# A change to a kernel

A Trainium2 kernel in Tile. Each change is traced through the code before it is run; then its result is given, and at the end why.

## The kernel

This version passes the check below. Parts that the changes do not touch are left out, as marked.

~~~python
from contextlib import ExitStack
from itertools import chain
# ... lines 3 to 9 stand in the diff
BF16 = mybir.dt.bfloat16
F8 = mybir.dt.float8e4
AF = mybir.ActivationFunctionType
OP = mybir.AluOpType
AX = mybir.AxisListType
PSUM = bass.MemoryType.PSUM
P = 128
D = 512
KD = D // P
EPS = 1e-5
ALPHA = 0.2
KEEP = 64.0
NO = -128.0
RANGE = 32.0
STEP = 2.0 ** 68
@with_exitstack
def kernel_body(
    ctx: ExitStack,
    tc: tile.TileContext,
    x, adj,
    l0_w_nb, l0_b_nb, l0_w_line, l0_b_line,
    l1_w_self, l1_b_self, l1_w_nb, l1_b_nb, l1_w_comb, l1_b_comb,
    l2_w, l2_a,
    l3_w1, l3_a1, l3_wo, l3_ao, l3_lin1_w, l3_lin1_b, l3_lin2_w, l3_lin2_b,
    out,
):
    nc = tc.nc
    N = x.shape[0]
    NT = -(-N // P)
    FULL = N // P
    H, HO = l2_w.shape[0], l2_w.shape[2]
    HC = HO + 1
    FF = l3_lin1_w.shape[1]
    KF = FF // P
    def rows(t):
        return min(P, N - t * P)
    def bcast(vec, n):
        return bass.AP(tensor=vec.tensor, offset=vec.offset, ap=[[0, P], [1, n]])
    const = ctx.enter_context(tc.tile_pool(name="const", bufs=1))
    big = ctx.enter_context(tc.tile_pool(name="big", bufs=1))
    dram = ctx.enter_context(tc.tile_pool(name="dram", bufs=1, space=bass.MemoryType.DRAM))
    ident = const.tile([P, P], F32, name="ident")
    make_identity(nc, ident)
    identb = const.tile([P, P], BF16, name="identb")
    nc.vector.tensor_copy(identb, ident)
    G = 8
    ones = const.tile([P, P], F32, name="ones")
    nc.vector.memset(ones, 1.0)
    half = const.tile([P, 1], F32, name="half")
    nc.vector.memset(half, -0.5)
    iso = const.tile([P, NT], F32, name="iso")
# ... lines 61 to 68 stand in the diff
    nc.gpsimd.memset(maskT[:, NT - 1, :], 0.0)
    nc.gpsimd.memset(maskT[:, :, N:], 0.0)
    r0_dram = dram.tile([N, D], F32, name="r0_dram")
    x1_dram = dram.tile([N, D], F32, name="x1_dram")
    z1_dram = dram.tile([N, D], F32, name="z1_dram")
    x2_dram = dram.tile([N, D], F32, name="x2_dram")
    x3_dram = dram.tile([N, D], F32, name="x3_dram")
    o_dram = [dram.tile([N, D], F32, name=f"o_dram{i}") for i in range(2)]
    behind = []
    def pe(ins):
        for i in ins.ins if isinstance(ins.ins, tuple) else (ins.ins,):
            if behind:
                tc.add_manual_dep(i, behind[0], mybir.DependencyInfo(
                    mybir.DependencyClass.NoSync, mybir.DependencyReason.DATA), reason="order")
            behind[:] = [i.name]
    def as_it_comes(ins):
        return ins
    def layer_norm(pool, y, n, dst):
        st = pool.tile([P, 6], F32, name="ln_st")
        nc.vector.bn_stats(st[:n], y)
        mv = pool.tile([P, 2], F32, name="ln_mv")
        nc.vector.bn_aggr(mv[:n], st[:n])
        rs = pool.tile([P, 1], F32, name="ln_rs")
        nc.vector.tensor_scalar(rs[:n], mv[:n, 1:2], EPS, None, op0=OP.add)
        nc.gpsimd.tensor_tensor(rs[:n], rs[:n], half[:n], OP.pow)
        nc.vector.tensor_scalar(dst, y, mv[:n, 0:1], rs[:n], op0=OP.subtract, op1=OP.mult)
    def transposed(pool, psum, src, n, name, order=as_it_comes):
        ps = psum.tile([P, KD, P], F32, name="ps_tr")
        for k in range(KD):
            order(nc.tensor.transpose(ps[:, k, :n], src[:, k * P:(k + 1) * P], ident[:n, :n]))
# ... lines 99 to 107 stand in the diff
                pe(nc.tensor.transpose(ps[:, ko, :], wr[:, ko * P:(ko + 1) * P], ident))
            nc.vector.tensor_copy(dst[:, :, ki * P:(ki + 1) * P], ps)
    fast = ctx.enter_context(ExitStack())
    ahead = fast.enter_context(tc.tile_pool(name="ahead", bufs=2))
    def weight_tile():
        return ahead.tile([P, KD, 2, D // 2 + H], F32, name="w", bufs=1)
    def weight():
        return weight_tile().rearrange("p k a c -> p (k a c)")[:, :KD * D].rearrange("p (k c) -> p k c", k=KD)
    def early(first, n, make):
        made = {}
        def get(i, **how):
            for j in range(len(made), min(i + first + 1, n)):
                made[j] = make(j, **how)
            return made[i]
        return get
    def load_weight(dst, src, queue):
        queue.dma_start(dst, src.rearrange("(k p) c -> p k c", p=P))
    def fetched(src, t, n, pool=ahead, name="rows", bufs=None):
        x_ = pool.tile([P, D], F32, name=name, bufs=bufs or (3 if pool is ahead else None))
        nc.sync.dma_start(x_[:n], src[t * P:t * P + n, :])
        return x_[:n]
    def head_weights(dst, src, k):
        return dst.rearrange("p (h o) -> p h o", h=H), src[:, k * P:(k + 1) * P, :].rearrange("h p o -> p h o")
    def one_weight(dst, src, k):
        return dst, src[k * P:(k + 1) * P, :]
    def head_vectors(a):
        return [bass.AP(tensor=a.tensor, offset=a.offset + i * HO, ap=[[0, P], [2 * HO, H], [1, HO]]) for i in range(2)]
    def one_vector(a):
        return [bass.AP(tensor=a.tensor, offset=a.offset + i * D, ap=[[0, P], [D, 1], [1, D]]) for i in range(2)]
    atts = ((l2_w, head_weights, head_vectors(l2_a), H), (l3_w1, head_weights, head_vectors(l3_a1), H),
# ... lines 138 to 150 stand in the diff
        nc.gpsimd.memset(yH[:, NT - 1, :].bitcast(F32), 0.0)
        nc.gpsimd.memset(yL[:, NT - 1, :].bitcast(F32), 0.0)
        ps_tr = phase.enter_context(tc.tile_pool(name="ps_tr", bufs=2, space=PSUM))
        ps_mm = phase.enter_context(tc.tile_pool(name="ps_mm", bufs=1, space=PSUM))
        ps_a = phase.enter_context(tc.tile_pool(name="ps_a", bufs=4, space=PSUM))
        sums = lambda dtype=F32, shape=(P, D): ps_a.tile(list(shape), dtype, name="acc", tag="acc")
        sm = phase.enter_context(tc.tile_pool(name="l01", bufs=2))
        def bias(src):
            b = sm.tile([P, D], F32, name="bias", bufs=1)
            nc.scalar.dma_start(b, src)
            return b
        def keep_y(t, n, pm):
            nc.scalar.copy(yH[:n, t, :], pm[:n])
            return nc.vector.tensor_sub(yL[:n, t, :], pm[:n], yH[:n, t, :].bitcast(F32))
        def product(xT, n, w, which, order=as_it_comes):
            pm = ps_mm.tile([P, D], F32, name=f"pm{which}")
# ... lines 167 to 216 stand in the diff
                if t > 1:
                    lows[t] = keep_y(t, n, product(xTs(t), n, wnT, 0, order))
# ... lines 219 to 254 stand in the diff
                    r0 = fetched(r0_dram, t, n)
# ... lines 256 to 261 stand in the diff
                    yield
            wnb, wself = [], weight2
            acc = sm.tile([P, D], F32, name="u")
            bias1 = sm.tile([P, D], F32, name="bias1", bufs=1)
            def weights1():
                spare = st.tile([P, KD, D], F32, name="spare", tag="spare")
                first = weight()
                nc.sync.dma_start(bias1, bcast(l1_b_comb, D))
                for i, (w_in, b_in, wc, dst) in enumerate(((l1_w_self, l1_b_self, first, wself),
                                                           (l1_w_nb, l1_b_nb, spare, None))):
                    bc = sm.tile([P, KD], F32, name="bc")
                    with nc.allow_non_contiguous_dma(reason="512 numbers, once"):
                        nc.sync.dma_start(bc, b_in.rearrange("(k p) -> p k", p=P))
                    load_weight(wc, l1_w_comb[i * D:(i + 1) * D, :], nc.sync)
                    if i == 0:
                        yield
                    if dst is None:
                        dst = weight()
                        wnb.append(dst)
                    for m in range(KD):
                        xT = transposed(ahead, ps_tr, fetched(w_in, m, P), P, "xT")
                        yield
                        nc.scalar.copy(dst[:, m, :], product(xT, P, wc, 1))
                        if i == 0 and m == 0:
                            nc.vector.tensor_scalar(acc, wc[:, 0, :], bc[:, 0:1], None, op0=OP.mult)
                        else:
                            nc.vector.scalar_tensor_tensor(acc, wc[:, m, :], bc[:, m:m + 1], acc,
                                                           op0=OP.mult, op1=OP.add)
                        yield
                pm = ps_mm.tile([P, D], F32, name="pm1")
                nc.tensor.matmul(pm, ones, acc, start=True, stop=True)
                nc.vector.tensor_add(bias1, pm, bias1)
                yield
            def vectors():
                spare = st.tile([P, KD, D], F32, name="spare", tag="spare")
                steps = [(layer, i, k) for layer in range(len(atts)) for i in range(2) for k in range(KD)]
                def load(s):
                    layer, i, k = steps[s]
                    w_src, w_view, a_srcs, heads = atts[layer]
                    ab, wr = spare[:, s // KD % 2, :], spare[:, 2 + s % 2, :]
                    if k == 0:
                        nc.sync.dma_start(ab.rearrange("p (h o) -> p h o", h=heads), a_srcs[i])
                    nc.sync.dma_start(*w_view(wr, w_src, k))
                    return ab, wr
                nxt = load(0)
                yield
                for s, (layer, i, k) in enumerate(steps):
                    (ab, wr), nxt = nxt, load(s + 1) if s + 1 < len(steps) else None
                    heads = atts[layer][3]
                    nc.vector.tensor_mul(wr, wr, ab)
# ... lines 312 to 345 stand in the diff
            for t in range(NT):
# ... lines 347 to 352 stand in the diff
                u = sm.tile([P, D], F32, name="u")
                nc.vector.tensor_add(u[:n], pm[:n], bias1[:n])
                nc.gpsimd.dma_start(z1_dram[t * P:t * P + n, :], u[:n])
                next(todo, None)
        with ExitStack() as ph:
            st = ph.enter_context(tc.tile_pool(name="l1b", bufs=2))
            for t in range(NT):
                n = rows(t)
                x1 = fetched(x1_dram, t, n, st, "x1")
                z1 = fetched(z1_dram, t, n, st, "z1")
                pa = sums()
                for g0 in range(0, NT, G):
                    g1 = min(g0 + G, NT)
                    mf = st.tile([P, G, P], F32R, name="mf")
                    nc.scalar.copy(mf[:, :g1 - g0, :], maskT[:, g0:g1, t * P:(t + 1) * P])
                    for j in range(g0, g1):
                        for y in (yH, yL):
                            nc.tensor.matmul(pa, mf[:, j - g0, :], y[:, j, :],
                                             start=(j == 0 and y is yH), stop=(j == NT - 1 and y is yL))
                u = sm.tile([P, D], F32, name="u")
                nc.vector.scalar_tensor_tensor(u[:n], pa[:n], rdeg[:n, t:t + 1], z1, op0=OP.mult, op1=OP.add)
                nc.vector.scalar_tensor_tensor(u[:n], u[:n], 0.0, x1, op0=OP.max, op1=OP.add)
                layer_norm(sm, u[:n], n, u[:n])
                nc.gpsimd.dma_start(x2_dram[t * P:t * P + n, :], u[:n])
    late = fast.enter_context(tc.tile_pool(name="late", bufs=1))
    R2 = late.tile([P, NT, D], F32, name="R2")
    nc.gpsimd.memset(R2[:, NT - 1, :], 0.0)
    vcol = late.tile([P, NT + 2, H], F32, name="vcol")
    bcol = late.tile([P, NT, H], F32, name="bcol")
# ... lines 382 to 388 left out
    for g in range(4):
        rows_m = ident[:, 32 * g:32 * g + 3 * H].rearrange("p (h i) -> p h i", i=3)
        rows_c = ident[:, 32 * g:32 * g + 12].rearrange("p (k q i) -> p k q i", k=2, q=2)
        nc.vector.tensor_reduce(pick_m[:, g], rows_m, AX.X, OP.add)
        nc.vector.tensor_reduce(pick_c[:, g], rows_c, AX.X, OP.add)
# ... lines 394 to 398 left out
    nc.vector.tensor_scalar(rdeg, iso, 0.0, None, op0=OP.is_equal, op1=OP.add, accum_out=okc[:, 3:4])
    expected = float(P * NT * (3 * H + 1))
    def split(pool, dst, src):
        rest = pool.tile([P, NT, H], F32, name="rest", bufs=1)[:, :src.shape[1], :src.shape[2]]
        nc.vector.tensor_copy(dst[:, :, :, 0], src)
        nc.vector.tensor_sub(rest, src, dst[:, :, :, 0])
        nc.vector.tensor_copy(dst[:, :, :, 1], rest)
        nc.vector.tensor_sub(rest, rest, dst[:, :, :, 1])
        nc.vector.tensor_copy(dst[:, :, :, 2], rest)
    def project(name, source, layer, v_dram, cuts):
        w_src, w_view, _, heads = atts[layer]
        w = weight_tile()
        hh = max(heads // 2, 1)
        for k in range(KD):
            for a in range(2):
                src = (w_src[4 * a:4 * a + 4, k * P:(k + 1) * P, :].rearrange("h p o -> p h o") if heads > 1 else
                       w_src[k * P:(k + 1) * P, a * D // 2:(a + 1) * D // 2].rearrange("p (h o) -> p h o", h=1))
                nc.scalar.dma_start(w[:, k, a, :D // 2].rearrange("p (h o) -> p h o", h=hh), src)
        nc.gpsimd.tensor_copy(w[:, :, :, D // 2:D // 2 + heads], wa[:, layer, :, :, :heads])
        with ExitStack() as ph:
            sm = ph.enter_context(tc.tile_pool(name=f"{name}_s", bufs=2))
            ps_tr = ph.enter_context(tc.tile_pool(name=f"{name}_ptr", bufs=2, space=PSUM))
            ps_mm = ph.enter_context(tc.tile_pool(name=f"{name}_pmm", bufs=2, space=PSUM))
            ps_v = ph.enter_context(tc.tile_pool(name=f"{name}_pv", bufs=2, space=PSUM))
            width = max(z - a for a, z in cuts) * P
            xs = early(1, NT, lambda t: source(sm, t, rows(t)))
            xTs = early(0, NT, lambda t: transposed(ahead, ps_tr, xs(t), rows(t), "xT"))
            for t in range(NT):
                n = rows(t)
                xT = xTs(t)
                pm = [ps_mm.tile([P, D // 2 + H], F32, name=f"pm{a}") for a in range(2)]
                for k in range(KD):
                    for a in range(2):
                        nc.tensor.matmul(pm[a][:n, :D // 2 + heads], xT[:, k, :n], w[:, k, a, :D // 2 + heads],
                                         start=(k == 0), stop=(k == KD - 1))
# ... lines 434 to 436 left out
                nc.vector.tensor_copy(d, pm[1][:n, D // 2:D // 2 + heads])
                b = sm.tile([P, H], F32, name="b")
                nc.vector.tensor_scalar(b[:n, :heads], pm[0][:n, D // 2:D // 2 + heads], -RANGE, RANGE,
                                        op0=OP.max, op1=OP.min)
                nc.scalar.activation(ecol[:n, t, :heads], d, AF.Exp, scale=ALPHA)
                nc.scalar.activation(ucol[:n, t, :heads], d, AF.Exp, scale=1.0 - ALPHA)
                for a in range(2):
                    to, src = R2[:n, t, a * D // 2:(a + 1) * D // 2], pm[a][:n, :D // 2]
                    if heads > 1:
                        nc.vector.tensor_mul(to.rearrange("p (h o) -> p h o", h=hh),
                                             src.rearrange("p (h o) -> p h o", h=hh),
                                             ecol[:n, t, a * hh:(a + 1) * hh, None].to_broadcast([n, hh, HO]))
                    else:
                        nc.scalar.activation(to, src, AF.Copy, scale=ecol[:n, t, 0:1])
                if heads > 1:
                    nc.scalar.activation(vcol[:n, t, :], b[:n, :], AF.Exp, scale=ALPHA - 1.0)
                    nc.gpsimd.tensor_scalar(bcol[:n, t, :], ucol[:n, t, :], -STEP * (1.0 + 2.0 ** -22), None,
                                            op0=OP.mult)
                a, z = next(c for c in cuts if c[0] <= t < c[1])
                if t == a:
                    vrow = sm.tile([heads, width], F32, name="vrow", bufs=1)
                ps = ps_v.tile([P, P], F32, name="ps_v")
                nc.tensor.transpose(ps[:heads, :n], b[:n, :heads], ident[:n, :n])
                nc.scalar.activation(vrow[:, (t - a) * P:(t - a) * P + n], ps[:heads, :n], AF.Exp, scale=ALPHA - 1.0)
                if t == z - 1:
                    cols = slice(a * P, a * P + (z - 1 - a) * P + n)
                    nc.sync.dma_start(v_dram[:, cols], vrow[:, :cols.stop - cols.start])
                    if heads > 1:
# ... lines 465 to 467 left out
                        for k in range(2):
                            nc.vector.tensor_scalar(pairs_c[:, a:z, :, k, 6 * k:6 * k + 3], parts_m[:, a:z, k::2, :],
                                                    -1.0, None, op0=OP.mult)
# ... lines 471 to 477 left out
            nc.vector.tensor_scalar(sq, sq, RANGE * RANGE, None, op0=OP.is_le, op1=OP.add,
                                    accum_out=okc[:, layer:layer + 1])
    class Weights:
        def __init__(self, stack, name, blocks, v_dram):
            self.blocks, self.v_dram = blocks, v_dram
            self.W = max(self.width(b) for b in range(len(blocks)))
            self.pool = stack.enter_context(tc.tile_pool(name=f"{name}_att", bufs=2))
        def width(self, b):
            return sum(rows(t) for t in range(*self.blocks[b]))
        def load(self, b, h):
            c0, w = self.blocks[b][0] * P, self.width(b)
            v = self.pool.tile([P, self.W], F32, name="v_bc", bufs=3 if self.W > 512 else 2)
            nc.sync.dma_start(v[:, :w], self.v_dram[h, c0:c0 + w].partition_broadcast(P))
            return v
        def weights(self, b, h, j, v):
            c0, w = self.blocks[b][0] * P, self.width(b)
            e = self.pool.tile([P, self.W], F32, name="e", bufs=4)
            nc.vector.scalar_tensor_tensor(e[:, :w], v[:, :w], ucol[:, j, h:h + 1], maskT[:, j, c0:c0 + w],
                                           op0=OP.max, op1=OP.mult)
            return e
        def above(self, b, h, j, e):
            w = self.width(b)
            c = self.pool.tile([P, self.W], F8, name="c", bufs=11)
            nc.scalar.activation(c[:, :w], e[:, :w], AF.Sigmoid, bias=bcol[:, j, h:h + 1], scale=STEP, saturate=False)
            return c
    nb = 2
    cuts = [-((-NT * i) // nb) for i in range(nb + 1)]
    blocks = list(zip(cuts[:-1], cuts[1:]))
    def heads_attention(name, att, dst):
        with ExitStack() as ph:
            ps_o = ph.enter_context(tc.tile_pool(name=f"{name}_po", bufs=4, space=PSUM))
            ps_d = ph.enter_context(tc.tile_pool(name=f"{name}_pd", bufs=1, space=PSUM))
            ps_t = ph.enter_context(tc.tile_pool(name=f"{name}_pt", bufs=2, space=PSUM))
            sm = ph.enter_context(tc.tile_pool(name=f"{name}_sm", bufs=2))
# ... lines 512 to 519 left out
            def copied(p):
                dT = sm.tile([P, Q], F32, name="dT")
                nc.scalar.copy(dT, p[:, :Q])
                return dT
            def folded(dT, pick):
                m = pick.shape[1]
                ps = ps_t.tile([P, 512], F32, name="ps_t")
                for t in range(3):
                    pe(nc.tensor.matmul(ps[:, m * t:m * t + m], dT[:, t * P:(t + 1) * P], pick, start=True, stop=True))
                return ps[:, :3 * m].rearrange("p (t g c) -> p t g c", t=3, g=4)
            def masks(b, p):
                c00 = att.blocks[b][0] * P
                for j in range(NT):
                    for g, c0, c1 in groups(b):
                        pe(nc.tensor.matmul(p[32 * g:32 * g + 3 * H, :c1 - c0], parts_m[:, j].rearrange("p h i -> p (h i)"),
                                            maskT[:, j, c00 + c0:c00 + c1], start=(j == 0), stop=(j == NT - 1)))
                    if j % 4 == 3:
                        yield
                dT = copied(p)
                yield
                ps = folded(dT, pick_m.rearrange("p g h -> p (g h)"))
                yield
                nc.vector.tensor_copy(sums_m[b].rearrange("p (g t) h -> p t g h", g=4), ps)
            def divisors(b, p, pair):
                for j, hs, cs in pair:
                    for h, c in zip(hs, cs):
                        for g, c0, c1 in groups(b):
                            pe(nc.tensor.matmul(p[32 * g:32 * g + 12, :c1 - c0], parts_c[:, j, h, :], c[:, c0:c1],
                                                start=(j == 0 and h == hs[0]), stop=(j == NT - 1 and h == hs[1])))
            def finish(b, h0, p, pair, oT):
# ... lines 550 to 553 left out
                yield
                yield
                sums = folded(dT, pick_c.rearrange("p g k q -> p (g k q)")).rearrange("p t g (k q) -> p t g k q", k=2)
                yield
                full = min(t1, FULL) - t0
                rc = sm.tile([P, 12, 2], F32, name="rc")
                by = lambda x_: x_.rearrange("p (g t) k -> p t g k", g=4)
                def turned(a0):
                    ps = ps_t.tile([P, 512], F32, name="ps_t").rearrange("p (t c) -> p t c", c=P)
                    for t in range(a0, min(a0 + 4, nt)):
                        n = rows(t0 + t)
                        pe(nc.tensor.transpose(ps[:n, t - a0, :], oT[:, a0 // 4, (t - a0) * P:(t - a0) * P + n], ident))
                    return ps
                def divided(a0, ps):
                    a1 = min(a0 + 4, nt)
                    o = sm.tile([P, 4, P], F32, name="o", bufs=3)
                    for n, a, z in [(P, a0, min(a1, full)), (rows(NT - 1), max(a0, full), a1)]:
# ... lines 571 to 573 left out
                        nc.vector.tensor_mul(o[:n, a - a0:z - a0].rearrange("p t (k c) -> p t k c", k=2),
                                             ps[:n, a - a0:z - a0].rearrange("p t (k c) -> p t k c", k=2),
                                             rc[:n, a:z, :, None].to_broadcast([n, m, 2, HO]))
                        r0 = (t0 + a) * P
                        rows_ = dst[r0:r0 + (m - 1) * P + n, h0 * HO:(h0 + 2) * HO]
# ... lines 579 to 582 left out
                for a0 in range(0, nt, 4):
                    ps = turned(a0)
                    yield
                    if a0 == 0:
                        nc.vector.tensor_mul(by(rc), sums[:, :, :, :, 1], by(vcol[:, t0:t0 + 12, h0:h0 + 2]))
                        nc.vector.tensor_add(by(rc), by(rc), sums[:, :, :, :, 0])
                        nc.vector.tensor_add(rc, rc, sums_m[b][:, :, h0:h0 + 2])
                        nc.vector.tensor_scalar(rc, rc, 1e-30, None, op0=OP.max)
                        nc.vector.reciprocal(rc, rc)
                    divided(a0, ps)
                    yield
            sums_m = [sm.tile([P, 12, H], F32, name="sums_m") for b in range(len(att.blocks))]
            for _ in masks(0, pd[1]):
                pass
            todo = iter(())
            for r, (b, h0) in enumerate(runs):
                w = att.width(b)
                parts = [(c, min(c + 4 * P, w)) for c in range(0, w, 4 * P)]
                hs = (h0, h0 + 1)
                vs = [att.load(b, h) for h in hs]
                po = [ps_o.tile([P, 512], F32, name="po", tag="po") for _ in parts]
                pair = []
                for j in range(NT):
                    es = [att.weights(b, h, j, v) for h, v in zip(hs, vs)]
                    cs = [att.above(b, h, j, e) for h, e in zip(hs, es)]
                    for i, (c0, c1) in enumerate(parts):
                        for k, (h, e) in enumerate(zip(hs, es)):
                            pe(nc.tensor.matmul(po[i][HO * k:HO * k + HO, :c1 - c0], R2[:, j, h * HO:(h + 1) * HO],
                                                e[:, c0:c1], start=(j == 0), stop=(j == NT - 1)))
# ... lines 612 to 615 left out
                    next(todo, None)
                oT = sm.tile([P, 3, 512], F32, name="oT", bufs=1)
                for i, (c0, c1) in enumerate(parts):
                    nc.scalar.copy(oT[:, i, :c1 - c0], po[i][:, :c1 - c0])
                todo = finish(b, h0, pd[r % 2], pair, oT)
                if h0 == H - 4 and b + 1 < len(att.blocks):
                    todo = chain(todo, masks(b + 1, pd[r % 2]))
            for _ in todo:
                pass
    def elu(pool, dst, src, n, w):
        e = pool.tile([P, D], F32, name="spare", bufs=2)
        nc.vector.tensor_scalar(e[:n, :w], src, 0.0, None, op0=OP.min)
        nc.scalar.activation(e[:n, :w], e[:n, :w], AF.Exp)
        nc.vector.tensor_scalar(dst, src, 0.0, None, op0=OP.max)
        nc.vector.scalar_tensor_tensor(dst, e[:n, :w], -1.0, dst, op0=OP.add, op1=OP.add)
    def plain(sm, t, n):
        return fetched(x2_dram, t, n)
    def summed(sm, t, n):
        o, x2 = fetched(o_dram[0], t, n), fetched(x2_dram, t, n, late, "spare", 2)
# ... lines 635 to 642 left out
    class Last:
        def __init__(self, ph, tag, flat, pool=None):
            self.ps_l = ph.enter_context(tc.tile_pool(name=f"{tag}ps_l4", bufs=3 if pool else 2, space=PSUM))
            self.sm = sm = ph.enter_context(tc.tile_pool(name=f"{tag}sm4", bufs=2))
            self.pool = pool
            ends = (0, KD * FF, KD * FF + KF * D, KD * FF + KF * D + KD * 512)
            self.lin1, self.lin2, self.hT = (flat[:, a:b].rearrange("p (k f) -> p k f", k=k)
                                             for a, b, k in zip(ends[:-1], ends[1:], (KD, KF, KD)))
# ... lines 651 to 658 left out
        def finish(self, sums, den, w, t0, t1):
            sm, hT = self.sm, self.hT
            rc = sm.tile([P, 512], F32, name="rc", bufs=1)
            nc.vector.reciprocal(rc[:, :w], den)
            for k in range(KD):
                nc.vector.tensor_mul(hT[:, k, :w], sums[k], rc[:, :w])
                elu(sm, hT[:, k, :w], hT[:, k, :w], P, w)
                if k % 2:
                    yield
            for c0 in range(t0, t1, 2):
                yield from self.mlp(c0, min(c0 + 2, t1), hT[:, :, (c0 - t0) * P:])
        def mlp(self, t0, t1, h):
            sm = self.sm
            w = sum(rows(t) for t in range(t0, t1))
# ... lines 673 to 677 left out
            for t in range(t0, t1):
                n = rows(t)
                x3s[t] = fetched(x3_dram, t, n, self.pool or sm)
                nc.gpsimd.tensor_add(x3s[t], x3s[t], self.b2[:n])
            for f in range(KF):
                pl = self.ps_l.tile([P, 512], F32, name="pl")
                for k in range(KD):
                    nc.tensor.matmul(pl[:, :w], self.lin1[:, k, f * P:(f + 1) * P], h[:, k, :w],
                                     start=(k == 0), stop=(k == KD - 1))
                nc.scalar.activation(gT[:, f, :w], pl[:, :w], AF.Relu, bias=self.b1[:, f:f + 1])
                if f % 2:
                    yield
            for t in range(t0, t1):
                n = rows(t)
                pl = self.ps_l.tile([P, 512], F32, name="pl")
                for f in range(KF):
                    nc.tensor.matmul(pl[:n], gT[:, f, (t - t0) * P:(t - t0) * P + n], self.lin2[:, f, :],
                                     start=(f == 0), stop=(f == KF - 1))
                    if f == KF // 2 - 1:
                        yield
# ... lines 698 to 701 left out
                yield
    quads = [(t, min(t + 4, NT)) for t in range(0, NT, 4)]
    def last_attention(ph, att, last):
        ps_n = ph.enter_context(tc.tile_pool(name="ps_n4", bufs=1, space=PSUM))
        ps_d = ph.enter_context(tc.tile_pool(name="ps_d4", bufs=1, space=PSUM))
        todo = iter(())
        for b, (t0, t1) in enumerate(quads):
            w = att.width(b)
            v = att.load(b, 0)
            pn = [ps_n.tile([P, 512], F32, name=f"pn{k}") for k in range(KD)]
# ... lines 712 to 727 left out
            sums = [last.hT[:, k, :w] for k in range(KD)]
# ... lines 729 to 735 left out
            left, todo = todo, last.finish(sums, den[:, :w], w, t0, t1)
# ... lines 737 to 741 left out
        for _ in todo:
            pass
    vd = [dram.tile([heads, N], F32, name=f"v_dram{i}") for i, heads in enumerate((H, H, 1))]
    for i, (source, dst) in enumerate(((plain, o_dram[0]), (summed, o_dram[1]))):
# ... lines 746 to 754 left out
    with tc.tile_pool(name="okp", bufs=1, space=PSUM) as pp, tc.tile_pool(name="oks", bufs=1) as sp:
# ... lines 756 to 764 left out
    def general(ctx):
# ... lines 766 to 778 left out
        with tc.tile_pool(name="gmask", bufs=2) as lp, tc.tile_pool(name="gps_tb", bufs=2, space=PSUM) as ps_tb:
            for t in range(NT):
# ... lines 781 to 786 left out
                for j in range(NT):
                    w = rows(j)
                    ps = ps_tb.tile([P, P], BF16, name="ps_tb")
# ... lines 790 to 796 left out
        def project(name, before, w_src, w_view, a_srcs, heads):
            o = D // heads
            with ExitStack() as ph:
                wp = ph.enter_context(tc.tile_pool(name=f"g{name}_w", bufs=1))
                sm = ph.enter_context(tc.tile_pool(name=f"g{name}_s", bufs=3))
                ps_tr = ph.enter_context(tc.tile_pool(name=f"g{name}_ptr", bufs=2, space=PSUM))
                ps_mm = ph.enter_context(tc.tile_pool(name=f"g{name}_pmm", bufs=2, space=PSUM))
                w = wp.tile([P, KD, D], F32, name="w")
                for k in range(KD):
                    dst, src = w_view(w[:, k, :], w_src, k)
# ... lines 807 to 812 left out
                for t in range(NT):
# ... lines 814 to 816 left out
                    pm = ps_mm.tile([P, D], F32, name="pm")
# ... lines 818 to 836 left out
        class Attention:
# ... lines 838 to 846 left out
            def row_max(self, b, h):
                t0, t1 = self.blocks[b]
                w = self.width(b)
                cols = slice(t0 * P, t0 * P + w)
# ... lines 851 to 857 left out
                for c0 in range(t0, t1, 4):
                    c1 = min(c0 + 4, t1)
                    ps = self.ps_t.tile([P, 4, P], F32, name="ps_t")
# ... lines 861 to 869 left out
            def ahead(self, b, h):
# ... lines 871 to 875 left out
            def shifts(self, b):
                t0, t1 = self.blocks[b]
                nt, hs = t1 - t0, self.heads
                ts_ = slice(t0, t1)
# ... lines 880 to 897 left out
                for c0 in range(0, nt, 4):
                    c1 = min(c0 + 4, nt)
                    ps = self.ps_t.tile([P, 4, P], F32, name="ps_t")
# ... lines 901 to 906 left out
            def load_shifts(self, b, h):
                t0, _ = self.blocks[b]
                w = self.width(b)
                bc = self.pool.tile([P, 2, self.W], F32, name="bc", bufs=1)
                src = self.ab_dram.rearrange("(a h) n -> a h n", h=self.heads)[:, h, t0 * P:t0 * P + w]
                nc.sync.dma_start(bc[:, :, :w], src.partition_broadcast(P))
                return bc
            def weights(self, b, h, j, bc):
                t0, _ = self.blocks[b]
# ... lines 916 to 924 left out
        def heads_attention(name, add):
            with ExitStack() as ph:
                ps_t = ph.enter_context(tc.tile_pool(name=f"g{name}_pt", bufs=2, space=PSUM))
# ... lines 928 to 930 left out
                cuts = [(NT * i) // nb for i in range(nb + 1)]
                att = Attention(ph, name, H, list(zip(cuts[:-1], cuts[1:])), ps_t)
                def main(b, h, bc, meanwhile):
# ... lines 934 to 949 left out
                    for c0 in range(t0, t1, 4):
                        c1 = min(c0 + 4, t1)
                        ps = ps_t.tile([P, 4, P], F32, name="ps_t")
# ... lines 953 to 956 left out
                        for n, a, e_ in ((P, c0, min(c1, FULL)), (rows(NT - 1), max(c0, FULL), c1)):
# ... lines 958 to 963 left out
                            dst = xa[:n, a:e_, h * HO:(h + 1) * HO]
# ... lines 965 to 974 left out
                for b in range(nb):
                    bc = att.load_shifts(b, 0)
                    for h in range(H):
                        nxt = att.load_shifts(b, h + 1) if h + 1 < H else None
# ... lines 979 to 985 left out
        with ExitStack() as ph:
            ps_t = ph.enter_context(tc.tile_pool(name="gps_t4", bufs=1, space=PSUM))
# ... lines 988 to 1040 left out
~~~

## The check

Each version is built for the chip and then run in the instruction-level simulator with its race detector on. The run must end, and the outputs must be finite and agree with the reference within bounds. A version can fail by a data race, a semaphore race, a deadlock, NaN or inf, wrong values, a read of memory that it has not written, or a refusal by the build. The simulator fills memory that was never written with NaN and refuses most reads of bytes that still belong to an earlier tile. Tile gives a tile its slot at its first write; tiles of one tag take their slots in the order in which the code first writes them, while other ready work may be reordered; a deadlock over slots is found when the kernel is built.

## Change 1, to the kernel above

~~~diff
--- before.py
+++ after.py
@@ -3,7 +3,7 @@
 import concourse.bass as bass
 import concourse.tile as tile
 from concourse import mybir, bass_isa
-from concourse.masks import make_identity, make_upper_triangular
+from concourse.masks import make_identity
 from concourse._compat import with_exitstack
 F32 = mybir.dt.float32
 F32R = mybir.dt.float32r
@@ -61,8 +61,6 @@
     has = const.tile([P, NT], F32, name="has")
     rdeg = const.tile([P, NT], F32, name="rdeg")
     rkeep = const.tile([P, NT], F32, name="rkeep")
-    for c, value in ((iso, 0.0), (has, 0.0), (rdeg, 1.0), (rkeep, 1.0)):
-        nc.vector.memset(c, value)
     dcol = const.tile([P, NT, H], F32, name="dcol")
     nc.vector.memset(dcol, 0.0)
     maskT = big.tile([P, NT, NT * P], F8, name="maskT")
@@ -99,9 +97,9 @@
         dst = pool.tile([P, KD, P], F32, name=name)
         nc.scalar.copy(dst[:, :, :n], ps[:, :, :n])
         return dst
-    def transpose_weight(pool, psum, dst, src):
+    def transpose_weight(room, psum, dst, src):
         for ki in range(KD):
-            wr = pool.tile([P, D], F32, name="wr", bufs=4)
+            wr = room[:, ki, :]
             nc.sync.dma_start(wr, src[ki * P:(ki + 1) * P, :])
             ps = psum.tile([P, KD, P], F32, name="ps_tr")
             for ko in range(KD):
@@ -138,13 +136,15 @@
             (l3_wo, one_weight, one_vector(l3_ao), 1))
     wa = const.tile([P, 3, KD, 2, H], F32, name="wa")
     def leaky(dst, u):
-        nc.vector.scalar_tensor_tensor(dst, u, 0.01, u, op0=OP.mult, op1=OP.max)
+        return nc.vector.scalar_tensor_tensor(dst, u, 0.01, u, op0=OP.mult, op1=OP.max)
     with ExitStack() as phase:
         yp = phase.enter_context(tc.tile_pool(name="y", bufs=1))
-        upper = yp.tile([P, P], BF16, name="upper")
-        make_upper_triangular(nc, upper)
-        below = yp.tile([P, P], BF16, name="below")
-        nc.vector.tensor_scalar(below, upper, -1.0, 1.0, op0=OP.mult, op1=OP.add)
+        cnts = yp.tile([P, NT], F32, name="cnts")
+        nc.vector.memset(cnts, 1.0)
+        over = yp.tile([P, 1], BF16, name="over")
+        nc.vector.memset(over, 0.5)
+        gate = yp.tile([P, 1], F32, name="gate")
+        nc.vector.memset(gate, -STEP / 2)
         weight2 = yp.tile([P, KD, D], F32, name="weight2")
         yH = yp.tile([P, NT, D], F32R, name="yH")
         yL = yp.tile([P, NT, D], F32R, name="yL")
@@ -167,50 +167,55 @@
             for k in range(KD):
                 order(nc.tensor.matmul(pm[:n], xT[:, k, :n], w[:, k, :], start=(k == 0), stop=(k == KD - 1)))
             return pm
+        HERE = NT - 4
+        cuts = [(b, min(b + 4, NT)) for b in range(0, NT, 4)]
+        cuts = cuts[-1:] + cuts[:-1]
+        turns = [t for b in cuts for t in range(*b)]
+        def load_mask(i, m):
+            n = rows(turns[i])
+            nc.gpsimd.dma_start(m[:n], adj[turns[i] * P:turns[i] * P + n, :], max_dma_last_dim=N * 2)
+            return m
+        def count(i, m):
+            t, n = turns[i], rows(turns[i])
+            nc.scalar.activation(m[:n], m[:n], AF.Sigmoid, bias=gate[:n], scale=STEP, accum_out=cnts[:n, t:t + 1])
+        def place(i, m, places, half_):
+            n = rows(turns[i])
+            c0, c1 = ((0, N // 2), (N // 2, N))[half_]
+            nc.vector.tensor_tensor_scan(places[:n, c0:c1], m[:n, c0:c1], over[:n].to_broadcast([n, c1 - c0]),
+                                         places[:n, c0 - 1:c0] if half_ else -KEEP - 0.5, OP.add, OP.min)
+            nc.vector.tensor_mul(m[:n, c0:c1], m[:n, c0:c1], places[:n, c0:c1])
+        def turn(i, m, psum, order=as_it_comes):
+            t, n = turns[i], rows(turns[i])
+            for g0 in range(0, NT, G):
+                g1 = min(g0 + G, NT)
+                ps = psum()
+                for j in range(g0, g1):
+                    w = rows(j)
+                    order(nc.tensor.transpose(ps[:w, j - g0, :n], m[:n, j * P:j * P + w], identb[:n, :n]))
+                parts = [(P, g0, min(g1, FULL))] + ([(rows(FULL), FULL, NT)] if g1 > FULL else [])
+                for w, a, b in parts:
+                    if a < b:
+                        nc.scalar.copy(maskT[:w, a:b, t * P:t * P + n], ps[:w, a - g0:b - g0, :n], saturate=False)
+                yield
         def rows_of(src):
             return early(2, NT, lambda t: fetched(src, t, rows(t)))
         with ExitStack() as ph:
-            st = ph.enter_context(tc.tile_pool(name="l0a", bufs=2))
+            st = ph.enter_context(tc.tile_pool(name="l0a", bufs=1))
             wnT, wlT = weight(), weight2
-            def load_mask(t):
-                n = rows(t)
-                m = st.tile([P, N], BF16, name="m")
-                nc.gpsimd.dma_start(m[:n], adj[t * P:t * P + n, :], max_dma_last_dim=N * 2)
-                return m
-            def count(t, m):
-                n = rows(t)
-                cnt = sm.tile([P, 1], F32, name="cnt")
-                nc.vector.tensor_scalar(m[:n], m[:n], 0.0, None, op0=OP.is_gt, op1=OP.add, accum_out=cnt[:n])
-                one = slice(t, t + 1)
-                nc.vector.tensor_scalar(iso[:n, one], cnt[:n], 0.0, None, op0=OP.is_equal)
-                nc.vector.tensor_scalar(has[:n, one], cnt[:n], 0.0, None, op0=OP.is_gt)
-                nc.vector.tensor_scalar(rkeep[:n, one], cnt[:n], KEEP, 1.0, op0=OP.min, op1=OP.max)
-                nc.vector.tensor_scalar(rdeg[:n, one], cnt[:n], 1.0, None, op0=OP.max)
-            def turn(t, m, order=as_it_comes):
-                n = rows(t)
-                for g0 in range(0, NT, G):
-                    g1 = min(g0 + G, NT)
-                    ps = sums(BF16, (P, G, P))
-                    for j in range(g0, g1):
-                        w = rows(j)
-                        order(nc.tensor.transpose(ps[:w, j - g0, :n], m[:n, j * P:j * P + w], identb[:n, :n]))
-                    parts = [(P, g0, min(g1, FULL))] + ([(rows(FULL), FULL, NT)] if g1 > FULL else [])
-                    for w, a, b in parts:
-                        if a < b:
-                            nc.scalar.copy(maskT[:w, a:b, t * P:t * P + n], ps[:w, a - g0:b - g0, :n],
-                                           saturate=False)
+            room = maskT[:, NT - 14:NT - 8, :].rearrange("p t c -> p (t c)").bitcast(F32)
+            room = room[:, :2 * KD * D].rearrange("p (k c) -> p k c", c=D)
             xs = rows_of(x)
             xTs = early(0, NT, lambda t, order=as_it_comes: transposed(ahead, ps_tr, xs(t), rows(t), "xT", order))
-            ms = {}
-            transpose_weight(st, ps_tr, wnT, l0_w_nb)
+            transpose_weight(room[:, :KD], ps_tr, wnT, l0_w_nb)
             lows = {}
             for t in range(2):
                 xT = xTs(t, order=pe)
                 lows[t] = keep_y(t, P, product(xT, P, wnT, 0, pe))
-            transpose_weight(st, ps_tr, wlT, l0_w_line)
+            transpose_weight(room[:, KD:], ps_tr, wlT, l0_w_line)
             b_line = bias(bcast(l0_b_line, D))
-            for i in range(2):
-                ms[i] = load_mask(i)
+            masks = early(1, HERE, lambda i: load_mask(i, st.tile([P, N], BF16, name="m", bufs=3)))
+            masks(0)
+            counted = turned = 0
             for t in range(NT):
                 n = rows(t)
                 order = pe if t < 3 else as_it_comes
@@ -219,36 +224,57 @@
                 xT = xTs(t)
                 if t + 1 < NT:
                     xTs(t + 1)
-                for q in range(0 if t == 2 else t - 1, t) if t > 1 else ():
-                    turn(q, ms[q], order)
-                    if q + 2 < NT:
-                        ms[q + 2] = load_mask(q + 2)
+                while turned < counted:
+                    for _ in turn(turned, masks(turned), lambda: sums(BF16, (P, G, P)), order):
+                        pass
+                    turned += 1
+                now = counted < min(HERE, -(-(t + 1) * HERE // (NT - 2)))
+                if now:
+                    m, places = masks(counted), st.tile([P, N], BF16, name="places", bufs=1)
+                    count(counted, m)
+                    with tc.issue_after(lows[t].ins):
+                        place(counted, m, places, 0)
                 pm = product(xT, n, wlT, 1, order)
                 u = sm.tile([P, D], F32, name="u")
                 nc.vector.tensor_add(u[:n], pm[:n], b_line[:n])
-                leaky(u[:n], u[:n])
+                low = leaky(u[:n], u[:n])
                 nc.gpsimd.tensor_add(u[:n], u[:n], xs(t))
                 nc.gpsimd.dma_start(r0_dram[t * P:t * P + n, :], u[:n])
-                with tc.issue_after(lows[t].ins):
-                    count(t, ms[t])
-            turn(NT - 1, ms[NT - 1])
-            nc.vector.reciprocal(rkeep, rkeep)
-            nc.vector.reciprocal(rdeg, rdeg)
+                if now:
+                    with tc.issue_after(low.ins):
+                        place(counted, m, places, 1)
+                    counted += 1
         with ExitStack() as ph:
             st = ph.enter_context(tc.tile_pool(name="l0b", bufs=1))
             b_nb = bias(bcast(l0_b_nb, D))
-            cuts = [(b, min(b + 4, NT)) for b in range(0, NT, 4)]
-            cuts = cuts[-1:] + cuts[:-1]
-            def kept(cum, b, j):
+            def kept(b, j):
                 cols, w = slice(b[0] * P, b[1] * P), (b[1] - b[0]) * P
-                nc.tensor.matmul(cum[:, :w], upper, maskT[:, j, cols], start=(j == 0), stop=True, skip_group_check=True)
                 kT = st.tile([P, 512], F32R, name="kT", bufs=2)
-                nc.vector.scalar_tensor_tensor(kT[:, :w], cum[:, :w], KEEP, maskT[:, j, cols],
-                                               op0=OP.is_le, op1=OP.mult)
+                nc.vector.tensor_scalar(kT[:, :w], maskT[:, j, cols], 0.0, None, op0=OP.is_lt)
                 return kT
-            def begin(b):
-                cum = ps_mm.tile([P, D], F32, name="pm0")
-                return cum, kept(cum, b, 0)
+            def other_masks():
+                places = st.tile([P, KD * D * 2], BF16, name="spare", tag="spare")
+                for i in range(HERE, NT):
+                    m = load_mask(i, ahead.tile([P, 2 * KD * (D + 2 * H)], BF16, name="w", tag="w", bufs=1)[:, :N])
+                    for _ in range(5):
+                        yield
+                    count(i, m)
+                    yield
+                    yield
+                    for half_ in range(2):
+                        place(i, m, places, half_)
+                        yield
+                        yield
+                    psum = (ps_mm.tile([P, G, P], BF16, name=f"pm{k % 2}") for k in range(3))
+                    for _ in turn(i, m, lambda: next(psum)):
+                        yield
+                nc.vector.tensor_scalar(iso, cnts, 0.0, None, op0=OP.is_equal)
+                nc.vector.tensor_scalar(rdeg, cnts, 1.0, None, op0=OP.max)
+                nc.vector.reciprocal(rdeg, rdeg)
+            def reciprocals(ts_):
+                one = rkeep[:, ts_]
+                nc.vector.tensor_scalar(one, cnts[:, ts_], KEEP, 1.0, op0=OP.min, op1=OP.max)
+                nc.vector.reciprocal(one, one)
             def finish(ts_, us):
                 for t in ts_:
                     n, u = rows(t), us[t]
@@ -256,6 +282,7 @@
                     nc.vector.tensor_add(u[:n], u[:n], b_nb[:n])
                     leaky(u[:n], u[:n])
                     yield
+                    nc.vector.tensor_scalar(has[:n, t:t + 1], cnts[:n, t:t + 1], 0.0, None, op0=OP.is_gt)
                     nc.vector.scalar_tensor_tensor(u[:n], u[:n], has[:n, t:t + 1], r0, op0=OP.mult, op1=OP.add)
                     layer_norm(sm, u[:n], n, u[:n])
                     nc.gpsimd.dma_start(x1_dram[t * P:t * P + n, :], u[:n])
@@ -312,34 +339,31 @@
                     nc.vector.tensor_reduce(wa[:, layer, k, i, :heads],
                                             wr.rearrange("p (h o) -> p h o", h=heads), AX.X, OP.add)
                     yield
-            todo, later = iter(()), chain(weights1(), vectors())
-            cum, kT = begin(cuts[0])
+            todo, first, later = iter(()), other_masks(), chain(weights1(), vectors())
+            kT = kept(cuts[0], 0)
             for i, b in enumerate(cuts):
                 ts_ = range(*b)
-                cols, w = slice(b[0] * P, b[1] * P), (b[1] - b[0]) * P
                 pa = {t: sums() for t in ts_}
                 for j in range(NT):
                     if j + 1 < NT:
-                        nc.tensor.matmul(cum[:, :w], below, maskT[:, j, cols], start=False, stop=True,
-                                         skip_group_check=True)
-                        nxt = kept(cum, b, j + 1)
+                        nxt = kept(b, j + 1)
                     elif i + 1 < len(cuts):
-                        cum, nxt = begin(cuts[i + 1])
+                        nxt = kept(cuts[i + 1], 0)
                     for t in ts_:
                         for y in (yH, yL):
                             nc.tensor.matmul(pa[t], kT[:, (t - b[0]) * P:(t - b[0] + 1) * P], y[:, j, :],
                                              start=(j == 0 and y is yH), stop=(j == NT - 1 and y is yL))
                     kT = nxt
                     next(todo, None)
-                    if i == 1 and j > 1 or i > 1 and j % 2 or i == 0 and j == 2:
-                        next(later, None)
+                    next(chain(first, later) if i else first, None)
+                reciprocals(slice(*b))
                 us = {}
                 for t in ts_:
                     n = rows(t)
                     us[t] = st.tile([P, D], F32, name=f"u{t - b[0]}")
                     nc.scalar.activation(us[t][:n], pa[t][:n], AF.Copy, scale=rkeep[:n, t:t + 1])
                 todo = finish(ts_, us)
-            for _ in later:
+            for _ in chain(first, later):
                 pass
             xs = rows_of(x1_dram)
             xTs = early(0, NT, lambda t: transposed(ahead, ps_tr, xs(t), rows(t), "xT"))
@@ -347,6 +371,7 @@
                 n = rows(t)
                 xT = xTs(t)
                 keep_y(t, n, product(xT, n, wnb[0], 0))
+                nc.vector.tensor_scalar(maskT[:, t, :], maskT[:, t, :], 0.0, None, op0=OP.not_equal, saturate=False)
                 if t + 1 < NT:
                     xTs(t + 1)
                 pm = product(xT, n, wself, 1)
~~~

### Trace

1. Hunks in order.
- Import: `make_upper_triangular` goes.
- Memsets of `iso`, `has`, `rdeg`, `rkeep` go.
- `transpose_weight` takes `room` in place of a pool; tag `wr` disappears.
- `leaky` returns its instruction.
- Pool `y`: `upper` and `below` become `cnts`, `over` and `gate`.
- New helpers `load_mask`, `count`, `place`, `turn`, plus `HERE`, `cuts`, `turns`.
- `l0a`: bufs=1; tags `m` (3) and `places` (1); `room` lies on `maskT[:, NT-14:NT-8]`.
- `l0b`: `kept` no longer uses PSUM; `other_masks` uses tags `spare`, `w`, `pm0`, `pm1`; `reciprocals` is new; `has` is written in `finish`; pacing changes.
- Layer 1 loop: in-place `not_equal` on `maskT[:, t, :]`.

2. Sizes. N is not printed. `room[:, :2 * KD * D]` needs 16384 bytes out of 6·NT·128, so NT ≥ 22; `psum` gives three tiles and `rc` has 12 rows for two blocks, so NT ≤ 24. The traces below take NT = 22, N = 2708, H = 8 as an example: FULL = 21, last tile 20 rows, HERE = 18.

3. Space, since the kernel is near the limit. Slots are rounded to 32 bytes. Visible const: 512+256+512+32+384+704+768 = 3168. `maskT`: 22·2816 = 61952. `ahead`: 8448+6144+4096 = 18688. `y`: 96+32+32+8192+45056+45056 = 98464. `l01`: 2048+4096+2048+4·64 = 8448. `l0a`: 5416 rounds to 5440, four times, 21760. Sum: 212480. The Trainium skill (SBUF page) gives about 208 KiB, some 212,800 bytes, so roughly 300 bytes remain. `l0b` is smaller: 4096+8192+8192 = 20480. It fits for these sizes, provided the left-out lines add no long-lived tile here.

4. Does `room` destroy mask bytes? It covers tiles 8 to 13, written by the weight DMAs and read by the transposes before `turn(0)` in trip 1. `turn` later writes `maskT[:w, a:b, t * P:t * P + n]`, through the same tile, so Tile orders those copies behind the transposes. The base offset 8·2816 is a multiple of 4. Tile 21, whose rows past 20 must be zero, is outside.

5. The padding columns do suffer: `memset(maskT[:, :, N:], 0.0)` precedes the DMAs, and `turn` for t = 21 writes 20 columns only. In tiles 8 to 13 columns 2708 to 2815 mostly keep weight bytes, possibly NaN patterns in F8. Who reads them? `kept` for block (20, 22) compares them with 0 and writes 0 or 1 to `kT`. Those are columns 20 to 127 of tile 21's stationary operand, hence output rows past n of `pa`, and only `pa[t][:n]` is copied. The `not_equal` pass makes them 0 or 1 before `mf` copies them, again into rows past n. Attention reads `width`, a sum of `rows`. The bytes were written, so no unwritten read occurs. What the simulator says of a NaN operand to a comparison stays a small doubt.

6. Values. `count` turns m in place into sigmoid(2^68·(m − 0.5)): 0 for 0, 1 for 1. This relies on adj having no positive entry at or below 0.5, where `is_gt` accepted any positive number; the input is not printed. `cnts` gets the row sum in fp32, and its memset to 1 only remains in padded rows, giving `iso` 0 and `rdeg` 1, as before.

7. Is the limit of 64 exact? State begins at −64.5, adds m, takes min with 0.5. Neighbour 1 gives −63.5, neighbour 64 gives −0.5, neighbour 65 gives 0.5 and it stays there. The old rule was inclusive count ≤ KEEP: the same 64. bf16 has 8 significant bits, and 64.5 needs exactly 8, so the carry at `places[:n, c0 - 1:c0]` is exact. m·places is negative when kept, 0.5 beyond, and ±0 without an edge. F8 rounding of −63.5 keeps the sign and ±0.5 is exact. `is_lt` selects kept edges; `not_equal` selects all edges and −0 counts as zero. Both hold.

8. Operands of the scan: m and the broadcast of `over` both start at partition 0 in SBUF, so the Vector page's quadrant warning does not apply. The initial value is a bf16 [n, 1], and that page allows a scalar operand at its own dtype. Whether the builder objects to a bf16 scan output cannot be settled from the code. The half-1 read of half 0 is a same-engine dependency through one tile, which Tile waits on.

9. Slots of `m` (3). `masks(0)` makes 0 and 1. Trip 0 counts row 0. Trip 1 turns 0, then `masks(1)` makes 2. Trip 2 turns 1, then `masks(2)` makes 3, in slot 0, already released by turn 0. Pacing: t = 8 gives ceil(8.1) = 9; t = 9 gives 9, so `now` is false; t = 18 gives 18. `turn(17)` falls in trip 19. All 18 are turned before `l0a` closes. `places` has one slot and each use ends before the next row's first write.

10. Could `issue_after` or `pe` close a cycle? Half 0 waits for `lows[t]`, half 1 for `low` of the same trip. `low` needs product 1 of trip t, whose PE chain contains only turns of rows counted in earlier trips. No edge returns from either to the current `place`.

11. Does block 0 or a later block read a column not yet turned? `turns` = 20, 21, 0..19, so the first 18 cover 20, 21, 0..15. Rows 16 to 19 come from `other_masks`, with 5+2+4+3 = 14 yields each, 56 in all. Blocks 0 and 1 supply 44 and block 2 the rest. `kept(cuts[5], 0)` is first called at the end of block 4, trip 110. `reciprocals` for (16, 20) is later still, and `has` is computed after its count. A fresh `chain(first, later)` each time keeps both generators' progress.

12. Tags in `other_masks`. `w` as [P, 4224] BF16 is 8448 bytes, the same as `weight_tile`, and N fits. `wnT` has its last reader in `l0a`. `spare` is 8192 bytes both ways, and `weights1` asks for `spare` and `w` only once `first` is exhausted. `turn` takes `pm0`, `pm1`, `pm0`, each 2048 bytes, one bank. PSUM is 2+2+4 = 8 banks. `cum` no longer holds `pm0`, so no accumulation group shares these banks.

13. Removed memsets. `rkeep` is written by `reciprocals` on all partitions of each block before its activation. `rdeg` and `iso` are written whole from `cnts` at the end of `other_masks`, before `l1b`. `has` is written `[:n]` just before its `[:n]` read. Uses inside the left-out part of `general` cannot be judged.

14. The in-place `not_equal` comes after every `kept` and before every `mf` copy; one tile, so Tile orders it. All 22 rows get it.

15. Weighing. No printed line shows a race, slot cycle or unwritten read. The riskiest access is `room` over `maskT`, closed by `turn` rewriting every column below N and by `pa[t][:n]` dropping the rest. Smaller doubts are the narrow margin, the bf16 scan output and NaN bytes under a comparison. The forecast is a pass.

Verdict before the run: it passes the check (chance of passing: 77 in 100).

### Result

The version produced NaN or inf.

~~~text
NonfiniteError: maskT_80 has 501 nan elements, 1.5289306640625%
~~~

## Trying a fix

Step 5 already found this. The message's 501 NaN in `maskT_80` are 1.5289306640625% of 32768 elements, the 128 by 256 operand of `kept` for block (20, 22). The padding columns need zeros again after the last transpose that reads `room`.

~~~diff
--- before.py
+++ after.py
@@ -216,4 +216,5 @@
             masks = early(1, HERE, lambda i: load_mask(i, st.tile([P, N], BF16, name="m", bufs=3)))
             masks(0)
+            nc.gpsimd.memset(maskT[:, NT - 14:NT - 8, N:], 0.0)
             counted = turned = 0
             for t in range(NT):
~~~

The new memset writes over bytes that `room` covers, so Tile holds it behind the weight transposes that read these bytes, and the `kept` and `not_equal` that read the padding behind it. It touches no column that `turn` writes and takes no space. The PE chain through the second `transpose_weight` needs no mask, so the wait on the Pool engine closes no cycle. What remains is a second fault hidden by the early stop, such as the scan's values or left-out readers of `has`. Chance of passing: 85 in 100.

The patched version passed the check.

The run confirms that zeros written again over the padding let this input pass; it was not made on a chip. The patch cures the fault for the check and keeps the borrowed room. It gives up some freedom of the Pool queue, where the new memset waits for the second weight's transposes. It also clears the padding of tile 13, which the weights never reached. By the printed code, moving the early `nc.gpsimd.memset(maskT[:, :, N:], 0.0)` there should do as well (not run).

## Why change 1 failed

The deciding rule, that a NaN operand of a comparison like `kept`'s fails a version even where its result is dropped, comes from the check and the message. Before the change, `wr` had its own pool tile, so nothing wrote over the padding after its memset. By the printed code, a padding column reaches only output rows past n, which `pa[t][:n]` drops, so a chip's outputs should be unharmed (not run).

On a chip. Only the checker objects to this; by the code and the pages no harm to the result on a chip follows (not run).

The trace in hindsight. Step 5 found the place and lost the verdict. It left "a small doubt" because the results are dropped past n. That tests whether outputs are harmed, while the check also fails a version for NaN met on the way.

Step 15 then called the access closed by "`turn` rewriting every column below N" and by `pa[t][:n]` dropping the rest, although `kept` reads beyond N and meets the NaN bytes before anything is dropped.

The "mostly" of step 5 can be made exact. At 2816 bytes a tile, the 16384 bytes of `room` cover tiles 8 to 12 whole and end at byte 2304 of tile 13, so the padding of tile 13 stayed clean. The space sum in step 3, 212480 bytes, recounts correctly.

To carry over. When a change borrows a cleared buffer as scratch under another dtype, compare the borrowed bytes with what is rewritten and with what every later instruction reads, padding included. Under this check a NaN in a float operand of a Vector instruction such as `kept`'s comparison fails even if its result is dropped.
